# A change to a kernel

A Trainium2 kernel in raw Bass for eight cores. Each change is traced through the code before it is run; then its result is given, and at the end why.

## The inputs

From the reference program:

~~~python
kernel_name = 'mk_seq_postln_d1_jaxref_4096_a620c1'
def setup_inputs(seed: int = 0):
    np.random.seed(seed)
    _w = jnp.asarray
    def _L0_attn_setup():
        import jax, jax.numpy as jnp
        import numpy as np
        from jax import lax
        BLOCK_LEN = 128
        NEG_INF = -1000000000.0
        key = jax.random.key(seed)
        ks = jax.random.split(key, 8)
        N, L, Dm = (2, 8192, 4096)
        W, H, dh = (1024, 16, 64)
        s = lambda fan: 1.0 / np.sqrt(fan)
        return {'inputs': jax.random.normal(ks[0], (N, L, Dm), jnp.float32), 'conv_w': jax.random.normal(ks[1], (3, Dm, 3 * W), jnp.float32) * s(3 * Dm), 'conv_b': jnp.zeros((3 * W,), jnp.float32), 'wq': jax.random.normal(ks[2], (W, H, dh), jnp.float32) * s(W), 'bq': jnp.zeros((H, dh), jnp.float32), 'wk': jax.random.normal(ks[3], (W, H, dh), jnp.float32) * s(W), 'bk': jnp.zeros((H, dh), jnp.float32), 'wv': jax.random.normal(ks[4], (W, H, dh), jnp.float32) * s(W), 'bv': jnp.zeros((H, dh), jnp.float32), 'wo': jax.random.normal(ks[5], (H, dh, W), jnp.float32) * s(H * dh), 'bo': jnp.zeros((W,), jnp.float32), 'proj_w': jax.random.normal(ks[6], (W, Dm), jnp.float32) * s(W), 'proj_b': jnp.zeros((Dm,), jnp.float32)}
    _L0_attn_in = _L0_attn_setup()
    def _L0_ffn_setup():
        import jax, jax.numpy as jnp
        import numpy as np
        B, L, H, Dh, M = (4, 2048, 16, 256, 1024)
        D = H * Dh
        key = jax.random.key(seed)
        kx, ku, kd, kp = jax.random.split(key, 4)
        x = jax.random.normal(kx, (B, L, D), dtype=jnp.float32)
        up = jax.random.normal(ku, (H, Dh, M), dtype=jnp.float32)
        down = jax.random.normal(kd, (H, M, Dh), dtype=jnp.float32)
        perm = jax.random.permutation(kp, D)
        return {'x': x, 'up': up, 'down': down, 'perm': perm}
    _L0_ffn_in = _L0_ffn_setup()
    _d = {
        "L0_attn_inputs": _L0_attn_in["inputs"],
        "L0_attn_conv_w": _L0_attn_in["conv_w"],
        "L0_attn_conv_b": _L0_attn_in["conv_b"],
        "L0_attn_wq": _L0_attn_in["wq"],
        "L0_attn_bq": _L0_attn_in["bq"],
        "L0_attn_wk": _L0_attn_in["wk"],
        "L0_attn_bk": _L0_attn_in["bk"],
        "L0_attn_wv": _L0_attn_in["wv"],
        "L0_attn_bv": _L0_attn_in["bv"],
        "L0_attn_wo": _L0_attn_in["wo"],
        "L0_attn_bo": _L0_attn_in["bo"],
        "L0_attn_proj_w": _L0_attn_in["proj_w"],
        "L0_attn_proj_b": _L0_attn_in["proj_b"],
        "L0_ffn_up": _L0_ffn_in["up"],
        "L0_ffn_down": _L0_ffn_in["down"],
        "L0_ffn_perm": _L0_ffn_in["perm"],
    }
    _x0 = _d["L0_attn_inputs"]
    _d["L0_attn_inputs"] = jax.random.normal(jax.random.fold_in(jax.random.key(seed), 1), (1, 8192, 4096), dtype=_x0.dtype)
    del _x0
    return _d
~~~

## The kernel

This version passes the check below.

~~~python
import numpy as np
import ml_dtypes
import concourse.bass as bass
import concourse.mybir as mybir
from contextlib import ExitStack
from concourse.bass_utils import run_bass_kernel_spmd
F32 = mybir.dt.float32
BF16 = mybir.dt.bfloat16
I32 = mybir.dt.int32
AF = mybir.ActivationFunctionType
ALU = mybir.AluOpType
AX = mybir.AxisListType
NCORE = 8
T = 1024
D = 4096
W = 1024
H = 16
CO = 3072
NB = 8
SEMS = ['cset', 'ck', 'xin', 'wsl0', 'wsl1', 'wld',
        'pe_conv', 'act_conv', 'dve_const', 'dve_khz',
        'pe_qkv', 'act_qkv',
        'pe_sc', 'dve_red', 'act_exp', 'dve_soft', 'dve_p', 'pe_tp', 'dve_pt',
        'pe_o', 'act_o',
        'pe_bvwo', 'dve_bvwo', 'pe_wo', 'act_wo',
        'xs0', 'xs1', 'pe_pj', 'dve_s1', 'act_sq', 'pe_st', 'yst0', 'yst1',
        'dve_ln', 'act_sd', 'pe_bc',
        'gat0', 'gat1', 'upl0', 'upl1', 'dnl0', 'dnl1', 'sct0', 'sct1',
        'dve_n', 'dve_yp', 'pe_up', 'act_g', 'pe_dn', 'dve_s2', 'dve_c2',
        'pe_st2', 's2l0', 's2l1', 'dve_fs', 'dve_fin', 'out0', 'out1']
def bf(t, o32, *shape):
    n = int(np.prod(shape))
    ap = t[:, o32:o32 + n // 2].bitcast(BF16)
    return fold(ap, shape)
def f32(t, o32, *shape):
    n = int(np.prod(shape))
    return fold(t[:, o32:o32 + n], shape)
def fold(ap, shape):
    if len(shape) == 1:
        return ap
    names = [f"d{i}" for i in range(len(shape))]
    return ap.rearrange("p (" + " ".join(names) + ") -> p " + " ".join(names),
                        **{n: s for n, s in zip(names, shape)})
class Mem:
    def __init__(self, nc, ent):
        self.nc = nc
        self.dram(nc)
        sb = lambda n, s, d: ent(nc.sbuf_tensor(n, s, d))
        self.c_ident = sb("c_ident", [128, 128], BF16)
        self.c_mask = sb("c_mask", [128, 1024], BF16)
        self.c_perm = sb("c_perm", [128, 32], I32)
        self.c_convb = sb("c_convb", [128, 24], F32)
        self.c_bq = sb("c_bq", [128, 8], F32)
        self.c_bqs = sb("c_bqs", [128, 8], F32)
        self.c_bk = sb("c_bk", [128, 8], F32)
        self.c_bv = sb("c_bv", [128, 8], F32)
        self.c_bvb = sb("c_bvb", [128, 8], BF16)
        self.c_bvwo = sb("c_bvwo", [128, 8], F32)
        self.c_bo = sb("c_bo", [128, 8], F32)
        self.c_projb = sb("c_projb", [128, 32], F32)
        self.c_onesb = sb("c_onesb", [128, 1], BF16)
        self.c_onesr = sb("c_onesr", [1, 128], F32)
        self.c_eps = sb("c_eps", [1, 1], F32)
        AR1 = sb("AR1", [128, 16448], F32)
        AR2 = sb("AR2", [128, 16384], F32)
        AR3 = sb("AR3", [128, 12288], F32)
        SC = sb("SC", [128, 4096], F32)
        SC2 = sb("SC2", [128, 1568], F32)
        SR = sb("SR", [128, 1536], F32)
        self.PS = ent(nc.psum_tensor("PS", [128, 8, 512], F32))
        self.x_bf = bf(AR1, 0, 32, 1026)
        self.qh = bf(AR1, 0, 8, 1024)
        self.khL = bf(AR1, 4096, 8, 1024)
        self.khH = bf(AR1, 8192, 8, 1024)
        self.vh = bf(AR1, 12288, 8, 1024)
        self.s1 = f32(AR1, 0, 32, 512)
        self.yp = f32(AR1, 0, 2, 2, 1024)
        self.ypbf = bf(AR1, 4096, 2, 2, 1024)
        self.hid = bf(AR1, 6144, 8, 1024)
        self.s2h = f32(AR1, 10240, 2, 2, 1024)
        self.sfin = f32(AR1, 0, 2, 2048)
        self.ofin = f32(AR1, 4096, 2, 2048)
        self.s2bf = bf(AR2, 0, 2, 2048)
        self.sq2bf = bf(AR2, 4096, 2, 2048)
        self.wq = bf(AR2, 0, 8, 1024)
        self.wk = bf(AR2, 4096, 8, 1024)
        self.wv = bf(AR2, 8192, 8, 1024)
        self.pw = bf(AR2, 0, 8, 4096)
        self.qkv = bf(AR3, 0, 24, 1024)
        self.o = bf(AR3, 0, 8, 1024)
        self.ao = bf(AR3, 4096, 8, 1024)
        self.wo = bf(AR3, 8192, 8, 1024)
        self.xstage = f32(AR3, 0, 2, 4, 512)
        self.m_rep = f32(AR3, 8192, 1024)
        self.A_rep = f32(AR3, 9216, 1024)
        self.m2bc = f32(AR3, 8192, 2, 512)
        self.A2bc = f32(AR3, 9216, 2, 512)
        self.m2rep = f32(AR3, 0, 2048)
        self.A2rep = f32(AR3, 2048, 2048)
        self.wstream = bf(SC, 0, 2, 8, 512)
        self.s1bf = bf(SC, 2048, 2, 512)
        self.sqbf = bf(SC, 2560, 2, 512)
        self.up_bf = bf(SC, 0, 2, 2, 1024)
        self.dn_bf = bf(SC, 2048, 2, 8, 256)
        self.p = bf(SC2, 0, 8, 128)
        self.pT4 = bf(SC2, 512, 2, 8, 128)
        self.pT2 = bf(SC2, 512, 2, 1024)
        self.nmx = f32(SC2, 1536, 8)
        self.ssum8 = f32(SC2, 1544, 8)
        self.rec8 = f32(SC2, 1552, 8)
        self.slotA = SR[0:1, 0:512]
        self.slotB = SR[0:1, 512:1024]
        self.slotC = SR[0:1, 1024:1536]
        self.flat = self.PS[:, :, :].rearrange("p b n -> p (b n)")
        self.ptbank = [self.PS[:, 4, :].bitcast(BF16),
                       self.PS[:, 7, :].bitcast(BF16)]
    def dram(self, nc):
        def ein(n, s, d):
            return nc.dram_tensor(n, s, d, kind="ExternalInput")
        self.xT = ein("xT", [D, 1152], F32)
        self.conv_w = ein("conv_w", [3, D, CO], F32)
        self.conv_b = ein("conv_b", [128, 24], F32)
        self.d_wq = ein("wq", [W, W], F32)
        self.d_wk = ein("wk", [W, W], F32)
        self.d_wv = ein("wv", [W, W], F32)
        self.d_bq = ein("bq", [128, 8], F32)
        self.d_bk = ein("bk", [128, 8], F32)
        self.d_bv = ein("bv", [128, 8], F32)
        self.d_wo = ein("wo", [W, W], F32)
        self.d_bo = ein("bo", [128, 8], F32)
        self.d_pw = ein("proj_w", [W, D], F32)
        self.d_pb = ein("proj_b", [128, 32], F32)
        self.d_up = ein("up", [H, 256, 1024], F32)
        self.d_dn = ein("down", [H, 1024, 256], F32)
        self.d_perm = ein("perm", [128, 32], I32)
        self.d_mask = ein("mask4", [128, 1024], BF16)
        self.d_ident = ein("ident", [128, 128], BF16)
        self.out_fm = nc.dram_tensor("out_fm", [D, T], F32, kind="ExternalOutput")
        self.y_sc = nc.dram_tensor("y_sc", [D, T], F32, kind="Internal")
        self.s2_sc = nc.dram_tensor("s2_sc", [D, T], F32, kind="Internal")
        rows = lambda t: t.ap().rearrange("(c p) n -> p c n", p=128)
        self.xT_r = rows(self.xT)
        self.y_r = rows(self.y_sc)
        self.s2_r = rows(self.s2_sc)
        self.out_r = rows(self.out_fm)
    def bank(self, b):
        return self.PS[:, b, :]
    def row(self, b):
        return self.PS[0:1, b, :]
    def obank(self, pr):
        return self.PS[:, 6 if pr else 5, :].rearrange("p (j n) -> p j n", j=4)
    def scores(self, pr):
        return self.flat[:, pr * 1024:(pr + 1) * 1024]
QKV_SEQ = ([('q', m, tt) for m in range(8) for tt in range(2)]
           + [('k', m, tt) for m in range(8) for tt in range(2)]
           + [('v', b, mh) for b in range(NB) for mh in range(2)])
def tensor_prog(t, M, S):
    wsl = [S['wsl0'], S['wsl1']]
    for gs in range(72):
        g6, s = gs // 12, gs % 12
        tap, k0 = s // 4, (s % 4) * 8
        t.wait_ge(wsl[gs % 2], 16 * (gs // 2 + 1))
        if gs < 4:
            t.wait_ge(S['xin'], 16 * (gs + 1))
        if s == 0 and g6 > 0:
            t.wait_ge(S['act_conv'], g6)
        for c in range(8):
            for n in range(4):
                for tt in range(2):
                    mm = t.matmul(M.PS[:, n * 2 + tt, :],
                                  M.wstream[:, gs % 2, c, n * 128:(n + 1) * 128],
                                  M.x_bf[:, k0 + c, tt * 512 + tap:tt * 512 + tap + 512],
                                  start=(s == 0 and c == 0),
                                  stop=(s == 11 and c == 7))
        mm.then_inc(S['pe_conv'], 1)
    for i, (kind, a, b) in enumerate(QKV_SEQ):
        if i == 0:
            t.wait_ge(S['wld'], 16)
            t.wait_ge(S['act_conv'], 6)
        if i == 16:
            t.wait_ge(S['wld'], 32)
        if i == 32:
            t.wait_ge(S['wld'], 48)
        if i >= 2:
            t.wait_ge(S['act_qkv'], i - 1)
        for k in range(8):
            if kind == 'q':
                l, r = M.wq[:, k, a * 128:(a + 1) * 128], M.qkv[:, k, b * 512:(b + 1) * 512]
            elif kind == 'k':
                l, r = M.wk[:, k, a * 128:(a + 1) * 128], M.qkv[:, 8 + k, b * 512:(b + 1) * 512]
            else:
                l, r = M.qkv[:, 16 + k, a * 128:(a + 1) * 128], M.wv[:, k, b * 512:(b + 1) * 512]
            mm = t.matmul(M.bank(i % 2), l, r, start=(k == 0), stop=(k == 7))
        mm.then_inc(S['pe_qkv'], 1)
    for it in range(16):
        b, hg, pr = it // 2, it % 2, it % 2
        sc8 = M.scores(pr).rearrange("p (j n) -> p j n", j=8)
        if it == 0:
            t.wait_ge(S['act_qkv'], 48)
            t.wait_ge(S['dve_khz'], 2)
        if it >= 2:
            t.wait_ge(S['act_exp'], it - 1)
        for hl in range(8):
            h = hg * 8 + hl
            kh = M.khH if h % 2 else M.khL
            t.matmul(sc8[:, hl, :], M.qh[:, h // 2, b * 128:(b + 1) * 128],
                     kh[:, h // 2, b * 128:(b + 1) * 128],
                     start=(hl % 4 == 0), stop=False)
        for hl in range(8):
            mm = t.matmul(sc8[:, hl, :], M.c_ident[:, :], M.c_mask[:, 0:128],
                          start=False, stop=(hl % 4 == 3))
        mm.then_inc(S['pe_sc'], 1)
        t.wait_ge(S['dve_p'], it + 1)
        if it >= 2:
            t.wait_ge(S['dve_pt'], it - 1)
        for hl in range(8):
            mm = t.transpose(M.ptbank[pr][:, hl * 128:(hl + 1) * 128],
                             M.p[:, hl, :], M.c_ident[:, :])
        mm.then_inc(S['pe_tp'], 1)
        t.wait_ge(S['dve_pt'], it + 1)
        if it >= 2:
            t.wait_ge(S['act_o'], it - 1)
        ob = M.obank(pr)
        for hl in range(8):
            h = hg * 8 + hl
            off = (h % 2) * 64
            mm = t.matmul(ob[off:off + 64, hl // 2, :],
                          M.vh[:, b, h * 64:(h + 1) * 64], M.pT4[:, pr, hl, :],
                          start=True, stop=True,
                          tile_position=(0, 64) if h % 2 else None)
        mm.then_inc(S['pe_o'], 1)
    t.wait_ge(S['act_o'], 16)
    t.wait_ge(S['wld'], 64)
    for mo in range(8):
        for kc in range(8):
            mm = t.matmul(M.PS[:, 1, mo:mo + 1], M.wo[:, kc, mo * 128:(mo + 1) * 128],
                          M.c_bvb[:, kc:kc + 1], start=(kc == 0), stop=(kc == 7))
    mm.then_inc(S['pe_bvwo'], 1)
    for i in range(16):
        m, tt = i // 2, i % 2
        if i == 0:
            t.wait_ge(S['dve_bvwo'], 1)
        if i >= 2:
            t.wait_ge(S['act_wo'], i - 1)
        for c in range(8):
            mm = t.matmul(M.bank(i % 2), M.wo[:, c, m * 128:(m + 1) * 128],
                          M.o[:, c, tt * 512:(tt + 1) * 512],
                          start=(c == 0), stop=(c == 7))
        mm.then_inc(S['pe_wo'], 1)
    t.wait_ge(S['wld'], 80)
    t.wait_ge(S['act_wo'], 16)
    t.wait_ge(S['cset'], 3)
    for tt in range(2):
        def stats(pn):
            t.wait_ge(S['act_sq'], tt * 32 + pn + 1)
            t.matmul(M.row(2), M.c_onesb[:, :], M.s1bf[:, pn % 2, :],
                     start=(pn == 0), stop=(pn == 31))
            t.matmul(M.row(3), M.c_onesb[:, :], M.sqbf[:, pn % 2, :],
                     start=(pn == 0), stop=(pn == 31)).then_inc(S['pe_st'], 1)
        for n in range(32):
            fn = tt * 32 + n
            if fn >= 2:
                t.wait_ge(S['dve_s1'], fn - 1)
            for k in range(8):
                mm = t.matmul(M.bank(fn % 2), M.pw[:, k, n * 128:(n + 1) * 128],
                              M.ao[:, k, tt * 512:(tt + 1) * 512],
                              start=(k == 0), stop=(k == 7))
            mm.then_inc(S['pe_pj'], 1)
            if n >= 2:
                stats(n - 2)
        stats(30)
        stats(31)
        t.wait_ge(S['dve_ln'], 8 * tt + 6)
        t.matmul(M.bank(4), M.c_onesr[:, :], M.slotA, start=True, stop=True)
        t.matmul(M.bank(5), M.c_onesr[:, :], M.slotB, start=True,
                 stop=True).then_inc(S['pe_bc'], 1)
    upl, dnl = [S['upl0'], S['upl1']], [S['dnl0'], S['dnl1']]
    def stats2(hs, m):
        q, ch, tt = m // 4, (m // 2) % 2, m % 2
        if m == 0:
            t.wait_ge(S['dve_c2'], hs + 1)
        src = M.s2bf if q == 0 else M.sq2bf
        mm = t.matmul(M.row(4 + 2 * q + tt), M.c_onesb[:, :],
                      src[:, hs % 2, ch * 1024 + tt * 512:ch * 1024 + (tt + 1) * 512],
                      start=(hs == 0 and ch == 0), stop=(hs == H - 1 and ch == 1))
        if m == 7:
            mm.then_inc(S['pe_st2'], 1)
    for h in range(H):
        for m in range(8):
            mf = h * 8 + m
            if m == 0:
                t.wait_ge(upl[h % 2], 16 * (h // 2 + 1))
                t.wait_ge(S['dve_yp'], h + 1)
                if h >= 1:
                    t.wait_ge(S['dve_s2'], 2 * h)
            if mf >= 2:
                t.wait_ge(S['act_g'], mf - 1)
            for tt in range(2):
                for kc in range(2):
                    mm = t.matmul(M.bank((m % 2) * 2 + tt),
                                  M.up_bf[:, h % 2, kc, m * 128:(m + 1) * 128],
                                  M.ypbf[:, h % 2, kc, tt * 512:(tt + 1) * 512],
                                  start=(kc == 0), stop=(kc == 1))
            mm.then_inc(S['pe_up'], 1)
            if h >= 1:
                stats2(h - 1, m)
        t.wait_ge(S['act_g'], h * 8 + 8)
        t.wait_ge(dnl[h % 2], 16 * (h // 2 + 1))
        for dh in range(2):
            for tt in range(2):
                for mc in range(8):
                    mm = t.matmul(M.bank(dh * 2 + tt),
                                  M.dn_bf[:, h % 2, mc, dh * 128:(dh + 1) * 128],
                                  M.hid[:, mc, tt * 512:(tt + 1) * 512],
                                  start=(mc == 0), stop=(mc == 7))
            mm.then_inc(S['pe_dn'], 1)
    for m in range(8):
        stats2(H - 1, m)
    t.wait_ge(S['dve_s2'], 2 * H)
    for tt in range(2):
        t.wait_ge(S['dve_ln'], 16 + 8 * tt + 6)
        t.matmul(M.bank(tt * 2), M.c_onesr[:, :], M.slotA, start=True, stop=True)
        t.matmul(M.bank(tt * 2 + 1), M.c_onesr[:, :], M.slotB, start=True,
                 stop=True).then_inc(S['pe_bc'], 1)
def row_stats(v, M, S, k, row_s, row_q, dst_m, dst_a, bc_m, bc_a):
    ln, n0 = S['dve_ln'], 8 * k
    v.tensor_copy(M.slotA, row_s).then_inc(ln, 1)
    v.tensor_copy(M.slotB, row_q).then_inc(ln, 1)
    v.wait_ge(ln, n0 + 1)
    v.tensor_scalar_mul(M.slotA, M.slotA, 1.0 / D).then_inc(ln, 1)
    v.wait_ge(ln, n0 + 3)
    v.tensor_mul(M.slotC, M.slotA, M.slotA).then_inc(ln, 1)
    v.wait_ge(ln, n0 + 4)
    v.scalar_tensor_tensor(M.slotB, M.slotB, 1.0 / D, M.slotC,
                           ALU.mult, ALU.subtract).then_inc(ln, 1)
    v.wait_ge(S['act_sd'], k + 1)
    v.reciprocal(M.slotB, M.slotC).then_inc(ln, 1)
    v.wait_ge(S['pe_bc'], k + 1)
    v.tensor_copy(dst_m, bc_m).then_inc(ln, 1)
    v.tensor_copy(dst_a, bc_a).then_inc(ln, 1)
def vector_prog(v, M, S):
    v.wait_ge(S['ck'], 144)
    v.tensor_scalar_mul(M.c_bqs[:, :], M.c_bq[:, :], 0.125).then_inc(S['dve_const'], 1)
    v.tensor_copy(M.c_bvb[:, :], M.c_bv[:, :]).then_inc(S['dve_const'], 1)
    v.wait_ge(S['pe_conv'], 72)
    v.memset(M.khL[64:128, :, :], 0).then_inc(S['dve_khz'], 1)
    v.memset(M.khH[0:64, :, :], 0).then_inc(S['dve_khz'], 1)
    for it in range(16):
        pr = it % 2
        v.wait_ge(S['pe_sc'], it + 1)
        v.reduce_max(M.nmx[:, pr:pr + 1], M.scores(pr), axis=AX.X,
                     negate=True).then_inc(S['dve_red'], 1)
        v.wait_ge(S['act_exp'], it + 1)
        v.reduce_sum(M.ssum8, M.p, axis=AX.X).then_inc(S['dve_soft'], 1)
        v.wait_ge(S['dve_soft'], 2 * it + 1)
        v.reciprocal(M.rec8, M.ssum8).then_inc(S['dve_soft'], 1)
        v.wait_ge(S['dve_soft'], 2 * it + 2)
        for hl in range(8):
            op = v.tensor_scalar(M.p[:, hl, :], M.p[:, hl, :],
                                 M.rec8[:, hl:hl + 1], None, ALU.mult)
        op.then_inc(S['dve_p'], 1)
        v.wait_ge(S['pe_tp'], it + 1)
        if it >= 2:
            v.wait_ge(S['pe_o'], it - 1)
        v.tensor_copy(M.pT2[:, pr, :], M.ptbank[pr]).then_inc(S['dve_pt'], 1)
    v.wait_ge(S['pe_bvwo'], 1)
    v.scalar_tensor_tensor(M.c_bvwo[:, :], M.PS[:, 1, 0:8], 1.0, M.c_bo[:, :],
                           ALU.mult, ALU.add).then_inc(S['dve_bvwo'], 1)
    xs = [S['xs0'], S['xs1']]
    for tt in range(2):
        if tt == 1:
            v.wait_ge(S['yst0'], 16 * 8)
            v.wait_ge(S['yst1'], 16 * 8)
        for n in range(32):
            fn, gi = tt * 32 + n, tt * 8 + n // 4
            v.wait_ge(S['pe_pj'], fn + 1)
            v.wait_ge(xs[gi % 2], 16 * (gi // 2 + 1))
            v.scalar_tensor_tensor(M.s1[:, n, :], M.bank(fn % 2),
                                   M.c_projb[:, n:n + 1],
                                   M.xstage[:, (n // 4) % 2, n % 4, :],
                                   ALU.add, ALU.add).then_inc(S['dve_s1'], 1)
        v.wait_ge(S['pe_st'], 32 * (tt + 1))
        row_stats(v, M, S, tt, M.row(2), M.row(3),
                  M.m_rep[:, tt * 512:(tt + 1) * 512],
                  M.A_rep[:, tt * 512:(tt + 1) * 512], M.bank(4), M.bank(5))
    gat, sct = [S['gat0'], S['gat1']], [S['sct0'], S['sct1']]
    def norm(h):
        n0 = 4 * h
        v.wait_ge(gat[h % 2], 32 * (h // 2 + 1))
        if h == 0:
            v.wait_ge(S['dve_ln'], 16)
        if h >= 2:
            v.wait_ge(S['pe_up'], 8 * (h - 1))
        for j in range(2):
            y = M.yp[:, h % 2, j, :]
            v.tensor_sub(y, y, M.m_rep).then_inc(S['dve_n'], 1)
            v.wait_ge(S['dve_n'], n0 + 2 * j + 1)
            v.tensor_mul(y, y, M.A_rep).then_inc(S['dve_n'], 1)
        v.wait_ge(S['dve_n'], n0 + 4)
        v.tensor_copy(M.ypbf[:, h % 2, :, :], M.yp[:, h % 2, :, :]).then_inc(S['dve_yp'], 1)
    norm(0)
    for h in range(H):
        if h + 1 < H:
            norm(h + 1)
        for dh in range(2):
            v.wait_ge(S['pe_dn'], 2 * h + dh + 1)
            if dh == 0 and h >= 2:
                v.wait_ge(sct[h % 2], 32 * (h // 2))
            v.tensor_add(M.s2h[:, h % 2, dh, :], M.flat[:, dh * 1024:(dh + 1) * 1024],
                         M.yp[:, h % 2, dh, :]).then_inc(S['dve_s2'], 1)
        if h >= 2:
            v.wait_ge(S['pe_st2'], h - 1)
        v.wait_ge(S['dve_s2'], 2 * h + 2)
        sf = M.s2h[:, h % 2, :, :].rearrange("p a b -> p (a b)")
        v.tensor_copy(M.s2bf[:, h % 2, :], sf)
        v.tensor_mul(M.sq2bf[:, h % 2, :], sf, sf).then_inc(S['dve_c2'], 1)
    for tt in range(2):
        if tt == 0:
            v.wait_ge(S['pe_st2'], H)
        row_stats(v, M, S, 2 + tt, M.row(4 + tt), M.row(6 + tt),
                  M.m2bc[:, tt, :], M.A2bc[:, tt, :],
                  M.bank(tt * 2), M.bank(tt * 2 + 1))
    v.wait_ge(S['dve_ln'], 32)
    m2, A2 = M.m2bc.rearrange("p a b -> p (a b)"), M.A2bc.rearrange("p a b -> p (a b)")
    for j in range(2):
        v.tensor_copy(M.m2rep[:, j * 1024:(j + 1) * 1024], m2).then_inc(S['dve_fs'], 1)
        v.tensor_copy(M.A2rep[:, j * 1024:(j + 1) * 1024], A2).then_inc(S['dve_fs'], 1)
    v.wait_ge(S['dve_fs'], 4)
    s2l, outs = [S['s2l0'], S['s2l1']], [S['out0'], S['out1']]
    for q in range(16):
        v.wait_ge(s2l[q % 2], 16 * (q // 2 + 1))
        if q >= 2:
            v.wait_ge(outs[q % 2], 16 * (q // 2))
        v.tensor_sub(M.ofin[:, q % 2, :], M.sfin[:, q % 2, :], M.m2rep).then_inc(S['dve_fs'], 1)
        v.wait_ge(S['dve_fs'], 5 + q)
        v.tensor_mul(M.ofin[:, q % 2, :], M.ofin[:, q % 2, :], M.A2rep).then_inc(S['dve_fin'], 1)
def scalar_prog(s, M, S):
    for g6 in range(6):
        s.wait_ge(S['pe_conv'], 12 * (g6 + 1))
        if g6 == 0:
            s.wait_ge(S['ck'], 144)
        for n in range(4):
            gn = g6 * 4 + n
            for tt in range(2):
                op = s.activation(M.qkv[:, gn, tt * 512:(tt + 1) * 512],
                                  M.PS[:, n * 2 + tt, :], AF.Identity,
                                  bias=M.c_convb[:, gn:gn + 1])
        op.then_inc(S['act_conv'], 1)
    s.wait_ge(S['dve_const'], 2)
    for i, (kind, a, b) in enumerate(QKV_SEQ):
        bk, cols = M.bank(i % 2), slice(b * 512, (b + 1) * 512)
        s.wait_ge(S['pe_qkv'], i + 1)
        if kind == 'q':
            op = s.activation(M.qh[:, a, cols], bk, AF.Identity,
                              bias=M.c_bqs[:, a:a + 1], scale=0.125)
        elif kind == 'k':
            s.activation(M.khL[0:64, a, cols], bk[0:64, :], AF.Identity,
                         bias=M.c_bk[0:64, a:a + 1])
            op = s.activation(M.khH[64:128, a, cols], bk[64:128, :], AF.Identity,
                              bias=M.c_bk[64:128, a:a + 1])
        else:
            op = s.activation(M.vh[:, a, cols], bk, AF.Identity)
        op.then_inc(S['act_qkv'], 1)
    pf = M.p.rearrange("p a b -> p (a b)")
    for it in range(16):
        b, hg, pr = it // 2, it % 2, it % 2
        s.wait_ge(S['dve_red'], it + 1)
        if it >= 1:
            s.wait_ge(S['pe_tp'], it)
        s.activation(pf, M.scores(pr), AF.Exp,
                     bias=M.nmx[:, pr:pr + 1]).then_inc(S['act_exp'], 1)
        s.wait_ge(S['pe_o'], it + 1)
        s.activation(M.o[:, hg * 4:(hg + 1) * 4, b * 128:(b + 1) * 128],
                     M.obank(pr), AF.Identity).then_inc(S['act_o'], 1)
    s.wait_ge(S['dve_bvwo'], 1)
    for i in range(16):
        m, tt = i // 2, i % 2
        s.wait_ge(S['pe_wo'], i + 1)
        s.activation(M.ao[:, m, tt * 512:(tt + 1) * 512], M.bank(i % 2),
                     AF.Identity, bias=M.c_bvwo[:, m:m + 1]).then_inc(S['act_wo'], 1)
    xs = [S['xs0'], S['xs1']]
    def xload(tt, grp):
        gi = tt * 8 + grp
        if gi == 0:
            s.wait_ge(S['pe_wo'], 16)
        if gi >= 2:
            s.wait_ge(S['dve_s1'], 4 * (gi - 2) + 4)
        s.dma_start(M.xstage[:, grp % 2, :, :],
                    M.xT_r[:, grp * 4:(grp + 1) * 4,
                           1 + tt * 512:1 + (tt + 1) * 512]).then_inc(xs[gi % 2], 16)
    for tt in range(2):
        xload(tt, 0)
        xload(tt, 1)
        for n in range(32):
            fn = tt * 32 + n
            s.wait_ge(S['dve_s1'], fn + 1)
            if n >= 2:
                s.wait_ge(S['pe_st'], tt * 32 + n - 1)
            s.activation(M.s1bf[:, n % 2, :], M.s1[:, n, :], AF.Identity)
            s.activation(M.sqbf[:, n % 2, :], M.s1[:, n, :],
                         AF.Square).then_inc(S['act_sq'], 1)
            if n % 4 == 3 and n // 4 + 2 < 8:
                xload(tt, n // 4 + 2)
        s.wait_ge(S['dve_ln'], 8 * tt + 5)
        s.activation(M.slotC, M.slotB, AF.Sqrt, bias=M.c_eps[:, :]).then_inc(S['act_sd'], 1)
    for h in range(H):
        for m in range(8):
            s.wait_ge(S['pe_up'], h * 8 + m + 1)
            s.activation(M.hid[:, m, :],
                         M.flat[:, (m % 2) * 1024:(m % 2 + 1) * 1024],
                         AF.Gelu).then_inc(S['act_g'], 1)
    for tt in range(2):
        s.wait_ge(S['dve_ln'], 16 + 8 * tt + 5)
        s.activation(M.slotC, M.slotB, AF.Sqrt, bias=M.c_eps[:, :]).then_inc(S['act_sd'], 1)
    for q in range(1, 16, 2):
        s.wait_ge(S['dve_fin'], q + 1)
        s.dma_start(M.out_r[:, 2 * q:2 * q + 2, :],
                    M.ofin[:, 1, :].rearrange("p (c n) -> p c n", c=2)).then_inc(S['out1'], 16)
def gpsimd_prog(g, M, S):
    g.memset(M.c_onesb[:, :], 1.0).then_inc(S['cset'], 1)
    g.memset(M.c_onesr[:, :], 1.0).then_inc(S['cset'], 1)
    g.memset(M.c_eps[:, :], 1e-5).then_inc(S['cset'], 1)
    for dst, src in [(M.c_ident, M.d_ident), (M.c_mask, M.d_mask),
                     (M.c_perm, M.d_perm), (M.c_convb, M.conv_b), (M.c_bq, M.d_bq),
                     (M.c_bk, M.d_bk), (M.c_bv, M.d_bv), (M.c_bo, M.d_bo),
                     (M.c_projb, M.d_pb)]:
        g.dma_start(dst[:, :], src[:, :]).then_inc(S['ck'], 16)
    def xpart(part):
        if part >= 1:
            g.wait_ge(S['xin'], 16 * part)
        g.dma_start(M.x_bf[:, part * 8:(part + 1) * 8, :],
                    M.xT_r[:, part * 8:(part + 1) * 8, 0:1026]).then_inc(S['xin'], 16)
    wsl = [S['wsl0'], S['wsl1']]
    cw = [M.conv_w.ap()[tap].rearrange("(c p) n -> p c n", p=128) for tap in range(3)]
    wmat = lambda d: d.ap().rearrange("(c p) m -> p c m", p=128)
    xpart(0)
    for gs in range(72):
        g6, s = gs // 12, gs % 12
        tap, k0 = s // 4, (s % 4) * 8
        if gs >= 2:
            g.wait_ge(S['pe_conv'], gs - 1)
        g.dma_start(M.wstream[:, gs % 2, :, :],
                    cw[tap][:, k0:k0 + 8, g6 * 512:(g6 + 1) * 512]).then_inc(wsl[gs % 2], 16)
        if gs < 3:
            xpart(gs + 1)
        if gs == 61:
            g.dma_start(M.wq, wmat(M.d_wq)).then_inc(S['wld'], 16)
    g.wait_ge(S['wld'], 16)
    g.dma_start(M.wk, wmat(M.d_wk)).then_inc(S['wld'], 16)
    g.wait_ge(S['wld'], 32)
    g.dma_start(M.wv, wmat(M.d_wv)).then_inc(S['wld'], 16)
    g.wait_ge(S['pe_qkv'], 48)
    g.wait_ge(S['wld'], 48)
    g.dma_start(M.wo, wmat(M.d_wo)).then_inc(S['wld'], 16)
    g.wait_ge(S['wld'], 64)
    g.dma_start(M.pw.rearrange("p c (u n) -> p c u n", u=2),
                M.d_pw.ap().rearrange("(c p) (u n) -> p c u n", p=128,
                                      u=2)).then_inc(S['wld'], 16)
    gat, upl = [S['gat0'], S['gat1']], [S['upl0'], S['upl1']]
    dnl, sct = [S['dnl0'], S['dnl1']], [S['sct0'], S['sct1']]
    g.wait_ge(S['yst0'], 16 * 16)
    g.wait_ge(S['yst1'], 16 * 16)
    g.wait_ge(S['pe_st'], 64)
    def loads(h):
        if h >= 2:
            g.wait_ge(S['dve_s2'], 2 * (h - 1))
        for j in range(2):
            g.indirect_dma_start(
                M.yp[:, h % 2, j, :], None, M.y_sc[:, :],
                bass.IndirectOffsetOnAxis(ap=M.c_perm[:, 2 * h + j:2 * h + j + 1], axis=0)
            ).then_inc(gat[h % 2], 16)
        if h >= 2:
            g.wait_ge(S['pe_up'], 8 * (h - 1))
        g.dma_start(M.up_bf[:, h % 2, :, :],
                    M.d_up.ap()[h].rearrange("(c p) m -> p c m", p=128)).then_inc(upl[h % 2], 16)
        if h >= 2:
            g.wait_ge(S['pe_dn'], 2 * (h - 1))
        g.dma_start(M.dn_bf[:, h % 2, :, :],
                    M.d_dn.ap()[h].rearrange("(c p) m -> p c m", p=128)).then_inc(dnl[h % 2], 16)
    def scatter(h):
        g.wait_ge(S['dve_s2'], 2 * h + 2)
        for j in range(2):
            g.indirect_dma_start(
                M.s2_sc[:, :],
                bass.IndirectOffsetOnAxis(ap=M.c_perm[:, 2 * h + j:2 * h + j + 1], axis=0),
                M.s2h[:, h % 2, j, :], None).then_inc(sct[h % 2], 16)
    loads(0)
    loads(1)
    for h in range(H):
        if h >= 1:
            scatter(h - 1)
        if h + 2 < H:
            loads(h + 2)
    scatter(H - 1)
    s2l = [S['s2l0'], S['s2l1']]
    g.wait_ge(sct[0], 32 * 8)
    g.wait_ge(sct[1], 32 * 8)
    for q in range(16):
        if q >= 2:
            g.wait_ge(S['dve_fin'], q - 1)
        g.dma_start(M.sfin[:, q % 2, :].rearrange("p (c n) -> p c n", c=2),
                    M.s2_r[:, 2 * q:2 * q + 2, :]).then_inc(s2l[q % 2], 16)
def sync_prog(y, M, S):
    yst = [S['yst0'], S['yst1']]
    for tt in range(2):
        for n in range(1, 32, 2):
            y.wait_ge(S['dve_s1'], tt * 32 + n + 1)
            y.dma_start(M.y_r[:, n - 1:n + 1, tt * 512:(tt + 1) * 512],
                        M.s1[:, n - 1:n + 1, :]).then_inc(yst[(n // 2) % 2], 16)
    for q in range(0, 16, 2):
        y.wait_ge(S['dve_fin'], q + 1)
        y.dma_start(M.out_r[:, 2 * q:2 * q + 2, :],
                    M.ofin[:, 0, :].rearrange("p (c n) -> p c n", c=2)).then_inc(S['out0'], 16)
    y.wait_ge(S['out0'], 16 * 8)
    y.wait_ge(S['out1'], 16 * 8)
def build_nc():
    nc = bass.Bass("TRN2", target_bir_lowering=False)
    es = ExitStack()
    M = Mem(nc, es.enter_context)
    S = {n: es.enter_context(nc.semaphore(n)) for n in SEMS}
    with nc.Block() as block:
        @block.tensor
        def _(t):
            tensor_prog(t, M, S)
        @block.vector
        def _(v):
            vector_prog(v, M, S)
        @block.scalar
        def _(s):
            scalar_prog(s, M, S)
        @block.gpsimd
        def _(g):
            gpsimd_prog(g, M, S)
        @block.sync
        def _(y):
            sync_prog(y, M, S)
    return nc
def kernel(**inputs):
    x = np.ascontiguousarray(
        np.asarray(inputs["L0_attn_inputs"], np.float32).reshape(8192, D))
    gpad = np.zeros((8320, D), np.float32)
    gpad[1:8193] = x
    xTfull = np.ascontiguousarray(gpad.T)
    causal = np.tril(np.ones((128, 128), bool))
    mask = np.where(causal, np.float32(0.0), np.float32(-1e9))
    mask4 = np.ascontiguousarray(
        np.tile(mask, (1, 8)).astype(ml_dtypes.bfloat16))
    ident = np.eye(128, dtype=ml_dtypes.bfloat16)
    def get(n, *shape):
        return np.asarray(inputs["L0_" + n], np.float32).reshape(*shape)
    def cols(n, c):
        return np.ascontiguousarray(get(n, c, 128).T)
    common = {
        "conv_w": np.ascontiguousarray(get("attn_conv_w", 3, D, CO)),
        "conv_b": cols("attn_conv_b", 24),
        "wq": np.ascontiguousarray(get("attn_wq", W, W)),
        "wk": np.ascontiguousarray(get("attn_wk", W, W)),
        "wv": np.ascontiguousarray(get("attn_wv", W, W)),
        "bq": cols("attn_bq", 8),
        "bk": cols("attn_bk", 8),
        "bv": cols("attn_bv", 8),
        "wo": np.ascontiguousarray(get("attn_wo", W, W)),
        "bo": cols("attn_bo", 8),
        "proj_w": np.ascontiguousarray(get("attn_proj_w", W, D)),
        "proj_b": cols("attn_proj_b", 32),
        "up": np.ascontiguousarray(get("ffn_up", H, 256, 1024)),
        "down": np.ascontiguousarray(get("ffn_down", H, 1024, 256)),
        "perm": np.ascontiguousarray(np.asarray(inputs["L0_ffn_perm"], np.int32).reshape(32, 128).T),
        "mask4": mask4,
        "ident": ident,
    }
    in_maps = []
    for c in range(NCORE):
        m = dict(common)
        m["xT"] = np.ascontiguousarray(xTfull[:, c * T:c * T + 1152])
        in_maps.append(m)
    nc = build_nc()
    res = run_bass_kernel_spmd(nc, in_maps, core_ids=list(range(NCORE)))
    parts = [res.results[c]["out_fm"] for c in range(NCORE)]
    full = np.concatenate(parts, axis=1)
    return np.ascontiguousarray(full.T).reshape(1, 8192, D).astype(np.float32)
~~~

## The check

Each version is built for the chip and then run in the instruction-level simulator with its race detector on. The run must end, and the outputs must be finite and agree with the reference within bounds. A version can fail by a data race, a semaphore race, a deadlock, NaN or inf, wrong values, a read of memory that it has not written, or a refusal by the build. The simulator fills memory that was never written with NaN and refuses most reads of bytes that still belong to an earlier tile. The race detector takes semaphore waits and drains, with what follows from them, as order. Queue order serves between TensorE's matmuls and transposes, except in the row-tile case below; on another engine it does not order a compute instruction's write after an earlier compute instruction's read, whatever the distance. It also counts as data races, when nothing orders them, two engines on one PSUM bank and 32-partition quadrant, reads included; two matmuls from different row tiles of one tiling mode into one bank and quadrant; and two Pool instructions in which different Q7 cores both read or both write the same 16 partitions, the cores being counted from each operand's start partition. A wait on an engine's compute instruction covers its earlier compute instructions. Most reads of SBUF or PSUM bytes last written under another tensor's name are refused, padding included.

## Change 1, to the kernel above

~~~diff
--- before.py
+++ after.py
@@ -17,8 +17,18 @@
 H = 16
 CO = 3072
 NB = 8
-SEMS = ['cset', 'ck', 'xin', 'wsl0', 'wsl1', 'wld',
-        'pe_conv', 'act_conv', 'dve_const', 'dve_khz',
+NG = 8
+GROUPS = ([(c, g) for g in range(NG) for c in (0, 1)]
+          + [(c, g) for c in range(2, 23) for g in range(NG)]
+          + [(23, g) for g in (4, 5, 6, 7, 1, 2, 3, 0)])
+LAST = {c: max(i for i, cg in enumerate(GROUPS) if cg[0] == c) for c in range(24)}
+TAIL = len(GROUPS) - NG
+EVAC0 = {LAST[c] + (2 if c else 3): c for c in range(23)}
+EVAC1 = {LAST[c] + (3 if c else 4): c for c in range(23)}
+SEMS = ['cset', 'ck', 'xst0', 'xst1', 'xst2', 'xst3', 'xst4',
+        'wst0', 'wst1', 'wst2', 'wld',
+        'dve_v', 'dve_t', 'dve_u', 'act_u', 'pe_u', 'act_a', 'dve_ev',
+        'dve_const', 'dve_khz',
         'pe_qkv', 'act_qkv',
         'pe_sc', 'dve_red', 'act_exp', 'dve_soft', 'dve_p', 'pe_tp', 'dve_pt',
         'pe_o', 'act_o',
@@ -47,7 +57,7 @@
         self.dram(nc)
         sb = lambda n, s, d: ent(nc.sbuf_tensor(n, s, d))
         self.c_ident = sb("c_ident", [128, 128], BF16)
-        self.c_mask = sb("c_mask", [128, 1024], BF16)
+        self.c_mask = sb("c_mask", [128, 128], BF16)
         self.c_perm = sb("c_perm", [128, 32], I32)
         self.c_convb = sb("c_convb", [128, 24], F32)
         self.c_bq = sb("c_bq", [128, 8], F32)
@@ -61,15 +71,24 @@
         self.c_onesb = sb("c_onesb", [128, 1], BF16)
         self.c_onesr = sb("c_onesr", [1, 128], F32)
         self.c_eps = sb("c_eps", [1, 1], F32)
-        AR1 = sb("AR1", [128, 16448], F32)
-        AR2 = sb("AR2", [128, 16384], F32)
-        AR3 = sb("AR3", [128, 12288], F32)
-        SC = sb("SC", [128, 4096], F32)
-        SC2 = sb("SC2", [128, 1568], F32)
-        SR = sb("SR", [128, 1536], F32)
+        AR = sb("AR", [128, 52256], F32)
+        AR1 = AR[:, 0:16384]
+        AR2 = AR[:, 16384:32768]
+        AR3 = AR[:, 32768:45056]
+        SC = AR[:, 45056:49152]
+        SC2 = AR[:, 49152:50720]
+        SR = AR[:, 50720:52256]
         self.PS = ent(nc.psum_tensor("PS", [128, 8, 512], F32))
-        self.x_bf = bf(AR1, 0, 32, 1026)
+        self.V = bf(AR, 0, 32, 4, 512)
+        self.xstage5 = f32(AR, 32768, 5, 2, 2, 513)
+        self.wstage = f32(AR, 45056, 3, 3, 512)
+        self.U = bf(AR, 49664, 2, 4, 4, 128)
+        self.Uf = bf(AR, 49664, 2, 4, 512)
+        self.tsum = f32(AR, 51712, 512)
+        self.half = sb("half", [128, 512], F32)[:, :]
         self.qh = bf(AR1, 0, 8, 1024)
+        self.khLz = f32(AR1, 4096, 4096)
+        self.khHz = f32(AR1, 8192, 4096)
         self.khL = bf(AR1, 4096, 8, 1024)
         self.khH = bf(AR1, 8192, 8, 1024)
         self.vh = bf(AR1, 12288, 8, 1024)
@@ -97,7 +116,6 @@
         self.A2bc = f32(AR3, 9216, 2, 512)
         self.m2rep = f32(AR3, 0, 2048)
         self.A2rep = f32(AR3, 2048, 2048)
-        self.wstream = bf(SC, 0, 2, 8, 512)
         self.s1bf = bf(SC, 2048, 2, 512)
         self.sqbf = bf(SC, 2560, 2, 512)
         self.up_bf = bf(SC, 0, 2, 2, 1024)
@@ -117,8 +135,9 @@
     def dram(self, nc):
         def ein(n, s, d):
             return nc.dram_tensor(n, s, d, kind="ExternalInput")
-        self.xT = ein("xT", [D, 1152], F32)
-        self.conv_w = ein("conv_w", [3, D, CO], F32)
+        self.xeo = ein("xeo", [16, 128, 2, 2, 513], F32)
+        self.xT = ein("xT", [D, T], F32)
+        self.conv_w = ein("conv_w", [24, NG, 128, 3, 512], F32)
         self.conv_b = ein("conv_b", [128, 24], F32)
         self.d_wq = ein("wq", [W, W], F32)
         self.d_wk = ein("wk", [W, W], F32)
@@ -133,7 +152,7 @@
         self.d_up = ein("up", [H, 256, 1024], F32)
         self.d_dn = ein("down", [H, 1024, 256], F32)
         self.d_perm = ein("perm", [128, 32], I32)
-        self.d_mask = ein("mask4", [128, 1024], BF16)
+        self.d_mask = ein("mask", [128, 128], BF16)
         self.d_ident = ein("ident", [128, 128], BF16)
         self.out_fm = nc.dram_tensor("out_fm", [D, T], F32, kind="ExternalOutput")
         self.y_sc = nc.dram_tensor("y_sc", [D, T], F32, kind="Internal")
@@ -155,32 +174,29 @@
            + [('k', m, tt) for m in range(8) for tt in range(2)]
            + [('v', b, mh) for b in range(NB) for mh in range(2)])
 def tensor_prog(t, M, S):
-    wsl = [S['wsl0'], S['wsl1']]
-    for gs in range(72):
-        g6, s = gs // 12, gs % 12
-        tap, k0 = s // 4, (s % 4) * 8
-        t.wait_ge(wsl[gs % 2], 16 * (gs // 2 + 1))
-        if gs < 4:
-            t.wait_ge(S['xin'], 16 * (gs + 1))
-        if s == 0 and g6 > 0:
-            t.wait_ge(S['act_conv'], g6)
-        for c in range(8):
-            for n in range(4):
-                for tt in range(2):
-                    mm = t.matmul(M.PS[:, n * 2 + tt, :],
-                                  M.wstream[:, gs % 2, c, n * 128:(n + 1) * 128],
-                                  M.x_bf[:, k0 + c, tt * 512 + tap:tt * 512 + tap + 512],
-                                  start=(s == 0 and c == 0),
-                                  stop=(s == 11 and c == 7))
-        mm.then_inc(S['pe_conv'], 1)
+    for i, (c, g) in enumerate(GROUPS):
+        t.wait_ge(S['act_u'], i + 1)
+        t.wait_ge(S['dve_u'], i + 1)
+        if c < 2:
+            t.wait_ge(S['dve_v'], 2 * g + 2)
+        elif i == 0 or GROUPS[i - 1][0] != c:
+            t.wait_ge(S['dve_ev'], 2 * (c - 1))
+        for k in range(4):
+            for j, u in enumerate((0, 2, 3, 1)):
+                mm = t.matmul(M.bank((c % 2) * 4 + j), M.U[:, i % 2, u, k, :],
+                              M.V[:, g * 4 + k, j, :],
+                              start=(i % 8 == 0 and k == 0) if c > 1 else (g == 0 and k == 0),
+                              stop=(i == LAST[c] and k == 3))
+        mm.then_inc(S['pe_u'], 1)
     for i, (kind, a, b) in enumerate(QKV_SEQ):
         if i == 0:
             t.wait_ge(S['wld'], 16)
-            t.wait_ge(S['act_conv'], 6)
+            t.wait_ge(S['dve_ev'], 46)
         if i == 16:
             t.wait_ge(S['wld'], 32)
         if i == 32:
             t.wait_ge(S['wld'], 48)
+            t.wait_ge(S['dve_ev'], 48)
         if i >= 2:
             t.wait_ge(S['act_qkv'], i - 1)
         for k in range(8):
@@ -207,7 +223,7 @@
                      kh[:, h // 2, b * 128:(b + 1) * 128],
                      start=(hl % 4 == 0), stop=False)
         for hl in range(8):
-            mm = t.matmul(sc8[:, hl, :], M.c_ident[:, :], M.c_mask[:, 0:128],
+            mm = t.matmul(sc8[:, hl, :], M.c_ident[:, :], M.c_mask[:, :],
                           start=False, stop=(hl % 4 == 3))
         mm.then_inc(S['pe_sc'], 1)
         t.wait_ge(S['dve_p'], it + 1)
@@ -342,9 +358,62 @@
     v.wait_ge(S['ck'], 144)
     v.tensor_scalar_mul(M.c_bqs[:, :], M.c_bq[:, :], 0.125).then_inc(S['dve_const'], 1)
     v.tensor_copy(M.c_bvb[:, :], M.c_bv[:, :]).then_inc(S['dve_const'], 1)
-    v.wait_ge(S['pe_conv'], 72)
-    v.memset(M.khL[64:128, :, :], 0).then_inc(S['dve_khz'], 1)
-    v.memset(M.khH[0:64, :, :], 0).then_inc(S['dve_khz'], 1)
+    xst = [S[f'xst{n}'] for n in range(5)]
+    wst = [S[f'wst{n}'] for n in range(3)]
+    def inputs(xg):
+        v.wait_ge(xst[xg % 5], 16 * (xg // 5 + 1))
+        e, o = M.xstage5[:, xg % 5, :, 0, :], M.xstage5[:, xg % 5, :, 1, :]
+        e0, e1, o0, o1 = e[:, :, 0:512], e[:, :, 1:513], o[:, :, 0:512], o[:, :, 1:513]
+        out = M.V[:, 2 * xg:2 * xg + 2, :, :]
+        v.tensor_sub(out[:, :, 0, :], e0, e1)
+        v.tensor_add(out[:, :, 1, :], o0, e1)
+        v.tensor_sub(out[:, :, 2, :], e1, o0)
+        v.tensor_sub(out[:, :, 3, :], o1, o0).then_inc(S['dve_v'], 1)
+    nt = 0
+    gathered = M.qkv.rearrange("p c (b r n) -> p c b r n", b=8, r=2)
+    def half_out(c, sign, r, last_u):
+        nonlocal nt
+        ps = [M.bank((c % 2) * 4 + j) for j in range(4)]
+        v.wait_ge(S['act_a'], c + 1)
+        v.wait_ge(S['dve_u'], last_u)
+        v.wait_ge(S['dve_ev'], 2 * c + r)
+        v.scalar_tensor_tensor(M.tsum, ps[2], sign, M.half,
+                               ALU.mult, ALU.add).then_inc(S['dve_t'], 1)
+        nt += 1
+        v.wait_ge(S['dve_t'], nt)
+        v.tensor_add(gathered[:, c, :, r, :],
+                     M.tsum.rearrange("p (b n) -> p b n", b=8),
+                     ps[3 if r else 0].rearrange("p (b n) -> p b n", b=8)
+                     ).then_inc(S['dve_ev'], 1)
+    for i, (c, g) in enumerate(GROUPS):
+        if c == 0:
+            inputs(2 * g)
+        if c == 1:
+            inputs(2 * g + 1)
+        w = M.wstage[:, i % 3, :, :]
+        v.wait_ge(wst[i % 3], 16 * (i // 3 + 1))
+        if i:
+            v.wait_ge(S['dve_u'], i)
+        n_out = sum(e < i for e in EVAC0) + sum(e < i for e in EVAC1)
+        if n_out:
+            v.wait_ge(S['dve_ev'], n_out)
+        v.tensor_add(M.tsum, w[:, 0, :], w[:, 1, :]).then_inc(S['dve_t'], 1)
+        nt += 1
+        if i >= 2:
+            v.wait_ge(S['pe_u'], i - 1)
+        v.wait_ge(S['dve_t'], nt)
+        v.tensor_add(M.Uf[:, i % 2, 2, :], M.tsum, w[:, 2, :])
+        v.tensor_sub(M.Uf[:, i % 2, 3, :], M.tsum, w[:, 2, :]).then_inc(S['dve_u'], 1)
+        if i in EVAC0:
+            half_out(EVAC0[i], 0.5, 0, i + 1)
+        if i in EVAC1:
+            half_out(EVAC1[i], -0.5, 1, i + 1)
+    v.wait_ge(S['pe_u'], TAIL + 5)
+    v.memset(M.khLz[64:128, :], 0).then_inc(S['dve_khz'], 1)
+    v.wait_ge(S['pe_u'], TAIL + 6)
+    v.memset(M.khHz[0:64, :], 0).then_inc(S['dve_khz'], 1)
+    half_out(23, 0.5, 0, len(GROUPS))
+    half_out(23, -0.5, 1, len(GROUPS))
     for it in range(16):
         pr = it % 2
         v.wait_ge(S['pe_sc'], it + 1)
@@ -435,17 +504,24 @@
         v.wait_ge(S['dve_fs'], 5 + q)
         v.tensor_mul(M.ofin[:, q % 2, :], M.ofin[:, q % 2, :], M.A2rep).then_inc(S['dve_fin'], 1)
 def scalar_prog(s, M, S):
-    for g6 in range(6):
-        s.wait_ge(S['pe_conv'], 12 * (g6 + 1))
-        if g6 == 0:
+    wst = [S[f'wst{n}'] for n in range(3)]
+    def half(c):
+        s.wait_ge(S['pe_u'], LAST[c] + 1)
+        if c >= 1:
+            s.wait_ge(S['dve_ev'], 2 * c)
+        s.activation(M.half, M.bank((c % 2) * 4 + 1), AF.Identity,
+                     bias=M.c_convb[:, c:c + 1], scale=0.5).then_inc(S['act_a'], 1)
+    for i, (c, g) in enumerate(GROUPS):
+        s.wait_ge(wst[i % 3], 16 * (i // 3 + 1))
+        if i >= 2:
+            s.wait_ge(S['pe_u'], i - 1)
+        if i == 0:
             s.wait_ge(S['ck'], 144)
-        for n in range(4):
-            gn = g6 * 4 + n
-            for tt in range(2):
-                op = s.activation(M.qkv[:, gn, tt * 512:(tt + 1) * 512],
-                                  M.PS[:, n * 2 + tt, :], AF.Identity,
-                                  bias=M.c_convb[:, gn:gn + 1])
-        op.then_inc(S['act_conv'], 1)
+        s.activation(M.Uf[:, i % 2, 0:2, :], M.wstage[:, i % 3, 0:2, :],
+                     AF.Identity).then_inc(S['act_u'], 1)
+        if i in EVAC0:
+            half(EVAC0[i])
+    half(23)
     s.wait_ge(S['dve_const'], 2)
     for i, (kind, a, b) in enumerate(QKV_SEQ):
         bk, cols = M.bank(i % 2), slice(b * 512, (b + 1) * 512)
@@ -487,7 +563,7 @@
             s.wait_ge(S['dve_s1'], 4 * (gi - 2) + 4)
         s.dma_start(M.xstage[:, grp % 2, :, :],
                     M.xT_r[:, grp * 4:(grp + 1) * 4,
-                           1 + tt * 512:1 + (tt + 1) * 512]).then_inc(xs[gi % 2], 16)
+                           tt * 512:(tt + 1) * 512]).then_inc(xs[gi % 2], 16)
     for tt in range(2):
         xload(tt, 0)
         xload(tt, 1)
@@ -525,30 +601,12 @@
                      (M.c_bk, M.d_bk), (M.c_bv, M.d_bv), (M.c_bo, M.d_bo),
                      (M.c_projb, M.d_pb)]:
         g.dma_start(dst[:, :], src[:, :]).then_inc(S['ck'], 16)
-    def xpart(part):
-        if part >= 1:
-            g.wait_ge(S['xin'], 16 * part)
-        g.dma_start(M.x_bf[:, part * 8:(part + 1) * 8, :],
-                    M.xT_r[:, part * 8:(part + 1) * 8, 0:1026]).then_inc(S['xin'], 16)
-    wsl = [S['wsl0'], S['wsl1']]
-    cw = [M.conv_w.ap()[tap].rearrange("(c p) n -> p c n", p=128) for tap in range(3)]
     wmat = lambda d: d.ap().rearrange("(c p) m -> p c m", p=128)
-    xpart(0)
-    for gs in range(72):
-        g6, s = gs // 12, gs % 12
-        tap, k0 = s // 4, (s % 4) * 8
-        if gs >= 2:
-            g.wait_ge(S['pe_conv'], gs - 1)
-        g.dma_start(M.wstream[:, gs % 2, :, :],
-                    cw[tap][:, k0:k0 + 8, g6 * 512:(g6 + 1) * 512]).then_inc(wsl[gs % 2], 16)
-        if gs < 3:
-            xpart(gs + 1)
-        if gs == 61:
-            g.dma_start(M.wq, wmat(M.d_wq)).then_inc(S['wld'], 16)
-    g.wait_ge(S['wld'], 16)
-    g.dma_start(M.wk, wmat(M.d_wk)).then_inc(S['wld'], 16)
-    g.wait_ge(S['wld'], 32)
-    g.dma_start(M.wv, wmat(M.d_wv)).then_inc(S['wld'], 16)
+    for n, (dst, src) in enumerate([(M.wq, M.d_wq), (M.wk, M.d_wk), (M.wv, M.d_wv)]):
+        g.wait_ge(S['pe_u'], TAIL + 1 + n)
+        if n:
+            g.wait_ge(S['wld'], 16 * n)
+        g.dma_start(dst, wmat(src)).then_inc(S['wld'], 16)
     g.wait_ge(S['pe_qkv'], 48)
     g.wait_ge(S['wld'], 48)
     g.dma_start(M.wo, wmat(M.d_wo)).then_inc(S['wld'], 16)
@@ -601,6 +659,19 @@
         g.dma_start(M.sfin[:, q % 2, :].rearrange("p (c n) -> p c n", c=2),
                     M.s2_r[:, 2 * q:2 * q + 2, :]).then_inc(s2l[q % 2], 16)
 def sync_prog(y, M, S):
+    xst = [S[f'xst{n}'] for n in range(5)]
+    wst = [S[f'wst{n}'] for n in range(3)]
+    def inputs(xg):
+        if xg >= 5:
+            y.wait_ge(S['dve_v'], xg - 4)
+        y.dma_start(M.xstage5[:, xg % 5, :, :, :], M.xeo[xg, :, :, :, :]).then_inc(xst[xg % 5], 16)
+    for i, (c, g) in enumerate(GROUPS):
+        if c < 2:
+            inputs(2 * g + c)
+        if i >= 3:
+            y.wait_ge(S['act_u'], i - 2)
+            y.wait_ge(S['dve_u'], i - 2)
+        y.dma_start(M.wstage[:, i % 3, :, :], M.conv_w[c, g, :, :, :]).then_inc(wst[i % 3], 16)
     yst = [S['yst0'], S['yst1']]
     for tt in range(2):
         for n in range(1, 32, 2):
@@ -640,18 +711,19 @@
         np.asarray(inputs["L0_attn_inputs"], np.float32).reshape(8192, D))
     gpad = np.zeros((8320, D), np.float32)
     gpad[1:8193] = x
-    xTfull = np.ascontiguousarray(gpad.T)
-    causal = np.tril(np.ones((128, 128), bool))
+    tok = np.arange(T).reshape(NB, 64, 2).transpose(0, 2, 1).reshape(-1)
+    order = tok[:128]
+    causal = order[:, None] >= order[None, :]
     mask = np.where(causal, np.float32(0.0), np.float32(-1e9))
-    mask4 = np.ascontiguousarray(
-        np.tile(mask, (1, 8)).astype(ml_dtypes.bfloat16))
     ident = np.eye(128, dtype=ml_dtypes.bfloat16)
     def get(n, *shape):
         return np.asarray(inputs["L0_" + n], np.float32).reshape(*shape)
     def cols(n, c):
         return np.ascontiguousarray(get(n, c, 128).T)
     common = {
-        "conv_w": np.ascontiguousarray(get("attn_conv_w", 3, D, CO)),
+        "conv_w": np.ascontiguousarray(
+            get("attn_conv_w", 3, NG, 4, 128, 24, 128)[[0, 2, 1]]
+            .transpose(4, 1, 3, 0, 2, 5)).reshape(24, NG, 128, 3, 512),
         "conv_b": cols("attn_conv_b", 24),
         "wq": np.ascontiguousarray(get("attn_wq", W, W)),
         "wk": np.ascontiguousarray(get("attn_wk", W, W)),
@@ -666,16 +738,20 @@
         "up": np.ascontiguousarray(get("ffn_up", H, 256, 1024)),
         "down": np.ascontiguousarray(get("ffn_down", H, 1024, 256)),
         "perm": np.ascontiguousarray(np.asarray(inputs["L0_ffn_perm"], np.int32).reshape(32, 128).T),
-        "mask4": mask4,
+        "mask": mask.astype(ml_dtypes.bfloat16),
         "ident": ident,
     }
     in_maps = []
     for c in range(NCORE):
         m = dict(common)
-        m["xT"] = np.ascontiguousarray(xTfull[:, c * T:c * T + 1152])
+        xc = gpad[c * T:c * T + 1026].reshape(513, 2, 16, 2, 128)
+        m["xeo"] = np.ascontiguousarray(xc.transpose(2, 4, 3, 1, 0))
+        m["xT"] = np.ascontiguousarray(x[c * T + tok].T)
         in_maps.append(m)
     nc = build_nc()
     res = run_bass_kernel_spmd(nc, in_maps, core_ids=list(range(NCORE)))
     parts = [res.results[c]["out_fm"] for c in range(NCORE)]
-    full = np.concatenate(parts, axis=1)
-    return np.ascontiguousarray(full.T).reshape(1, 8192, D).astype(np.float32)
+    full = np.empty((8192, D), np.float32)
+    for c in range(NCORE):
+        full[c * T + tok] = parts[c].T
+    return full.reshape(1, 8192, D)
~~~

### Trace

1. The diff, in its order.
- Constants: `GROUPS`, `LAST`, `TAIL`, `EVAC0` and `EVAC1` are built at import. New semaphores are `xst*`, `wst*`, `dve_v`, `dve_t`, `dve_u`, `act_u`, `pe_u`, `act_a`, `dve_ev`. `xin`, `wsl*`, `pe_conv` and `act_conv` go.
- `Mem`: `c_mask` shrinks to [128,128]. Six arenas become one `AR`, with new views `V`, `xstage5`, `wstage`, `U`/`Uf`, `tsum`. `half` is a separate tensor.
- DRAM: `xeo` is added, `xT` becomes [D,T], `conv_w` is regrouped, the mask is smaller.
- Tensor: the convolution becomes a two-output transformed form over banks `(c % 2) * 4 + j`.
- Vector: input transform, weight transform, `half_out`, and memsets of khL/khH.
- Scalar: two of the four U planes, plus `half(c)`.
- Pool: the conv stream goes, and wq/wk/wv wait on `pe_u`. Sync: streams inputs and weights.
- Host: tokens reordered within each 128 block, with mask, `xT` and output to match.

2. Space, in bytes per partition. The old arenas held 16448+16384+12288+4096+1568+1536 = 52320 words, 209280 bytes. The new one holds 52256 words, 209024 bytes. `half` adds 2048 and the mask loses 1792. The net is -256+2048-1792 = 0, so the total is that of the version that passes.

3. View bounds in `AR`. `V` takes 32·4·512/2 = 32768 words, 0 to 32768. `xstage5` takes 5·2·2·513 = 10260, ending at 43028, below 45056. `wstage` takes 4608, ending at 49664. `U` takes 2048, ending at 51712, and `tsum` ends at 52224, below 52256. No two of these overlap.

4. First trips of the group loop. `GROUPS` begins (0,0), (1,0), (0,1), (1,1). At i=0 Sync loads xg=0 and wstage slot 0. Scalar waits `wst0` ≥ 16 and `ck` ≥ 144, writes `Uf[:, 0, 0:2]` and raises `act_u` to 1. Vector transforms xg=0, forms `tsum`, writes planes 2 and 3, and raises `dve_u` to 1.
 Can TensorE hang at i=0 on `t.wait_ge(S['dve_v'], 2 * g + 2)`, which is 2? The second input block is transformed by Vector at i=1, before any `pe_u` wait, since `if i >= 2` guards it. At i=2g+1 Vector calls `inputs(2g+1)` ahead of its wait for `pe_u` ≥ 2g, so no cycle forms.

5. Reuse of slots. At i=2 both writers of U slot 0 wait `pe_u` ≥ 1, which is group 0 finished. The wstage slot for i=3 waits `act_u` ≥ 1 and `dve_u` ≥ 1; the latter sits on the last instruction that reads `w`, and a wait covers that engine's earlier instructions. Before the first evacuation, `tsum` is rewritten only after `v.wait_ge(S['dve_u'], i)`, so the readers of the previous value are done. xstage5 slot 0 is refilled at xg=5 after `dve_v` ≥ 1. Each slot has its own DMA semaphore, which answers the DMA page's warning on two DMAs in flight sharing one semaphore. These orders are closed.

6. Operands so far. Vector and ScalarE write bf16 only into SBUF. `half` is fp32 from a PSUM bank. The four matmuls per k go to four distinct banks with one `start` each at g=0,k=0, and c=0 and c=1 use banks 0–3 and 4–7, so the interleaved groups do not share a zero region. The Trainium skill's PSUM page makes `first_mm` clear a whole bank, which is harmless here.

7. The evacuation schedule is next: is every c in 0..22 given its own key?
 The first 16 entries alternate c, so index = 2g + c. `LAST[0]` = 14 and `LAST[1]` = 15. For c ≥ 2, `LAST[c]` = 8c+7, so 23, 31, and so on to 183 for c=22.
 `EVAC0 = {LAST[c] + (2 if c else 3): c for c in range(23)}` gives c=0 → 14+3 = 17, and c=1 → 15+2 = 17. The keys are equal. A dict comprehension keeps the last value, so `EVAC0[17]` = 1 and c=0 vanishes.
 `EVAC1` has c=0 → 14+4 = 18 and c=1 → 15+3 = 18, so again c=0 vanishes. Later keys, 25, 26, 33, 34, are distinct.

8. Consequence on ScalarE. At i=17 it waits `wst2` and `pe_u` ≥ 16, both met once groups 0 to 15 have run. It raises `act_u` to 18 and calls `half(1)`. There `s.wait_ge(S['pe_u'], LAST[c] + 1)` is 16, met. Then, as c ≥ 1, `s.wait_ge(S['dve_ev'], 2 * c)` asks for 2. `half(0)` was never called, so `act_a` is 0.

9. Who raises `dve_ev`? Only `half_out`. Vector at i=16 has `n_out` = 0 and no entry in either dict. At i=17 `n_out` is still 0, since no key is below 17. It writes U, raises `dve_u` to 18, then calls `half_out(1, 0.5, 0, 18)`. Its first wait is `v.wait_ge(S['act_a'], c + 1)`, which is 2. `act_a` is 0 and only ScalarE raises it, after the wait in step 8. Even past that, `dve_ev` ≥ 2 would be asked for while it stands at 0.

10. TensorE at i=16 has (2,0), a new c, so it waits `dve_ev` ≥ 2·(2−1) = 2. It stops with `pe_u` = 16. Sync goes on to i=20, where `act_u` ≥ 18 and `dve_u` ≥ 18 hold, and stops at i=21 on 19. Pool, after its constant loads, waits `pe_u` ≥ 185. All five engines stand still on every schedule: ScalarE needs `dve_ev`, Vector needs `act_a`, and every instruction that raises either stands behind these waits.

11. Does anything earlier fail? Only groups 0 to 17 have run; steps 4 to 6 found their orders closed. V is written once per block and read after `dve_v`. U's four planes are all written before TensorE reads, under `act_u` and `dve_u`. No read of unwritten bytes was found. No PSUM read happens at all before the stop.

12. Remaining places, briefly. The host layout [0,2,1] of taps puts w0, w2, w1 in the stage, so planes 2 and 3 are w0+w2±w1, which fits the transform with 0.5 scaling. The mask uses `order`, and the output is written back through `tok`. Neither matters, as the run does not get there.

13. Weighing: the key collision at 17 and 18 is fixed by constants and holds on every schedule. The forecast is a hang about one eleventh of the way through the convolution, with no earlier race seen.

Verdict before the run: it deadlocks (chance of passing: 2 in 100).

### Result

The version deadlocked.

~~~text
DeadlockException: Deadlock detected!
simulate(): machine quiescent with 5 timeline(s) still parked — deadlock:
  Core 0: DVE waits for ACT, ACT waits for DVE.
  Core 0: DVE is stuck at I-7135 (EventSemaphore, just before kernel.py:380): act_a (Sem116) is 0 and must be >= 2. ACT I-9784 (Activation, kernel.py:512) would add 1, but comes 1 instruction after I-9783, where ACT is stuck; 22 more instructions would add to it.
  Core 0: ACT is stuck at I-9783 (EventSemaphore, just before kernel.py:512): dve_ev (Sem117) is 0 and must be >= 2. DVE I-7140 (TensorTensor, kernel.py:384) would add 1, but comes 5 instructions after I-7135, where DVE is stuck; 45 more instructions would add to it.
  Core 0: PE is stuck at I-352 (EventSemaphore, just before kernel.py:186): dve_ev (Sem117) is 0 and must be >= 2. DVE I-7140 (TensorTensor, kernel.py:384) would add 1, but comes 5 instructions after I-7135, where DVE is stuck; 45 more instructions would add to it.
  Core 0: SP is stuck at I-11527 (EventSemaphore, just before kernel.py:674): act_u (Sem114) is 18 and must be >= 19. ACT I-9787 (Activation, kernel.py:520) would add 1, but comes 4 instructions after I-9783, where ACT is stuck; 173 more instructions would add to it.
  Core 0: PL is stuck at I-11175 (EventSemaphore, just before kernel.py:609): pe_u (Sem115) is 16 and must be >= 185. PE I-368 (Matmult, kernel.py:186) would add 1, but comes 16 instructions after I-352, where PE is stuck; 175 more instructions would add to it.
~~~

## Trying a fix

Steps 7 to 10 found this fault. In the message, DVE waits for `act_a` ≥ 2 at 0 and ACT for `dve_ev` ≥ 2 at 0, since c=0 and c=1 share keys 17 and 18. PE, SP and PL follow; c=0 needs keys 15 and 16.

~~~diff
--- before.py
+++ after.py
@@ -24,6 +24,6 @@
 LAST = {c: max(i for i, cg in enumerate(GROUPS) if cg[0] == c) for c in range(24)}
 TAIL = len(GROUPS) - NG
-EVAC0 = {LAST[c] + (2 if c else 3): c for c in range(23)}
-EVAC1 = {LAST[c] + (3 if c else 4): c for c in range(23)}
+EVAC0 = {LAST[c] + (2 if c else 1): c for c in range(23)}
+EVAC1 = {LAST[c] + (3 if c else 2): c for c in range(23)}
 SEMS = ['cset', 'ck', 'xst0', 'xst1', 'xst2', 'xst3', 'xst4',
         'wst0', 'wst1', 'wst2', 'wld',
~~~

Keys become 15, 16, 17, 18, 25 and on, all distinct and in order of c. Both halves of c=0 finish before TensorE passes its wait for `dve_ev` ≥ 2 at i=16. The earlier write into `qkv` lands on `xstage5` slot 0, last read by `inputs(15)`; the wait for `dve_u` ≥ 16 covers that read. No space changes. The tail orders recount cleanly; bf16 accuracy of the transformed convolution is the main remaining risk. Chance of passing: 85 in 100.

The patched version passed the check.

The run confirms that the check passes with two lines of `EVAC0` and `EVAC1` changed; the patched version was not run on a chip. The patch cures the fault: it gives c=0 both of its missing evacuations, and the waits it adds are those inside these calls and Vector's own waits on `dve_ev` that now count them. Nothing of the change is given up, and the code shows no other schedule with colliding keys. The bounds that the forecast worried about held.

## Why change 1 failed

The rule is in the code: equal keys of a dict comprehension overwrite one another, and a wait needs its increments. Before the change nothing could be lost this way: the evacuations were issued by plain loops over `g6`, `n` and `tt`, with no computed key.

A chip would hang too (not run): the missing increments are absent from the program itself, and the Trainium skill's page on debugging hangs names unsatisfiable semaphore waits as a usual cause.

The trace in hindsight. Step 7 decided it, by computing the equal keys; steps 8 to 10 followed the loss to the same five parked engines and values that the message prints.

Step 11 is false in "Only groups 0 to 17 have run": TensorE ran groups 0 to 15 (`pe_u` is 16), and groups 16 and 17 had only their U planes written.

Among the numbers that recount are 52320 words, the net 0 bytes, `LAST[22]` = 183 and `TAIL` + 1 = 185. The first run reported nothing before the hang. That run wrote no outputs, so it did not test step 12's tap order and token order; the patched version's pass supports them, as the patch leaves those lines alone.

To carry over. When a schedule is a dict keyed by computed loop indices, evaluate every key, especially where the first entries interleave differently from the rest, and check that its entries, with any calls made outside the dict, give the number of increments the waits expect.
